# A change to a kernel

A Trainium2 kernel in raw Bass. Each change is traced through the code before it is run; then its result is given, and at the end why.

## The inputs

From the reference program:

~~~python
kernel_name = 'mk_prb_d1_jaxref_r4_6a2564'
_drawn_inputs = setup_inputs
def setup_inputs(seed: int=0):
    np.random.seed(seed)
    _w = jnp.asarray
    def _L0_attn_setup():
        import jax, jax.numpy as jnp
        import numpy as np
        B, T, D = (2, 512, 256)
        H, W = (16, 64)
        HD = D // H
        key = jax.random.key(seed)
        ks = jax.random.split(key, 5)
        s = 0.02
        return {'x': jax.random.normal(ks[0], (B, T, D), dtype=jnp.float32), 'Wqkv': jax.random.normal(ks[1], (3 * D, D), dtype=jnp.float32) * s, 'bqkv': jax.random.normal(ks[2], (3 * D,), dtype=jnp.float32) * s, 'Wo': jax.random.normal(ks[3], (D, D), dtype=jnp.float32) * s, 'bo': jax.random.normal(ks[4], (D,), dtype=jnp.float32) * s}
    _L0_attn_in = _L0_attn_setup()
    def _L0_ffn_setup():
        import jax, jax.numpy as jnp
        import numpy as np
        DIM = 256
        HIDDEN = 768
        SCALE = 1.0 / 127.0
        def _dequant(w_int, dtype):
            return w_int.astype(dtype) * jnp.asarray(SCALE, dtype)
        key = jax.random.key(seed)
        k_x, k_g, k_u, k_d = jax.random.split(key, 4)
        x = jax.random.normal(k_x, (4, 512, DIM), dtype=jnp.float32)
        w_gate = jax.random.randint(k_g, (HIDDEN, DIM), -127, 128, dtype=jnp.int32)
        w_up = jax.random.randint(k_u, (HIDDEN, DIM), -127, 128, dtype=jnp.int32)
        w_down = jax.random.randint(k_d, (DIM, HIDDEN), -127, 128, dtype=jnp.int32)
        return {'x': x, 'w_gate': w_gate, 'w_up': w_up, 'w_down': w_down}
    _L0_ffn_in = _L0_ffn_setup()
    _d = {'L0_attn_x': _L0_attn_in['x'], 'L0_attn_Wqkv': _L0_attn_in['Wqkv'], 'L0_attn_bqkv': _L0_attn_in['bqkv'], 'L0_attn_Wo': _L0_attn_in['Wo'], 'L0_attn_bo': _L0_attn_in['bo'], 'L0_ffn_w_gate': _L0_ffn_in['w_gate'], 'L0_ffn_w_up': _L0_ffn_in['w_up'], 'L0_ffn_w_down': _L0_ffn_in['w_down']}
    _x0 = _d['L0_attn_x']
    _d['L0_attn_x'] = jax.random.normal(jax.random.fold_in(jax.random.key(seed), 1), (1, 4096, 256), dtype=_x0.dtype)
    del _x0
    return _d
def setup_inputs(seed=0):
    import zlib
    import numpy as np
    out = dict(_drawn_inputs(seed))
    spreads = {}
    factors = {'L0_attn_Wqkv': 64.0, 'L0_attn_bqkv': 64.0, 'L0_attn_Wo': 64.0, 'L0_attn_bo': 64.0}
    for name, (base, spread) in spreads.items():
        noise = np.random.default_rng([zlib.crc32(name.encode()), seed]).standard_normal(out[name].shape)
        drawn = base * np.exp(spread * noise) if base else spread * noise
        out[name] = jnp.asarray(drawn.astype(out[name].dtype))
    for name, factor in factors.items():
        out[name] = (out[name] * factor).astype(out[name].dtype)
    return out
~~~

## The kernel

This version passes the check below. Parts that the changes do not touch are left out, as marked.

~~~python
from contextlib import ExitStack
import numpy as np
import concourse.bass as bass
from concourse import mybir
ALU = mybir.AluOpType
ACT = mybir.ActivationFunctionType
AX = mybir.AxisListType
F32 = mybir.dt.float32
F32R = mybir.dt.float32r
BF16 = mybir.dt.bfloat16
I32 = mybir.dt.int32
P = 128
T, D, HID = 4096, 256, 768
H, HD, W = 16, 16, 64
CH = 256
NC = T // CH
TPC = CH // P
KT = D // P
HT = HID // P
NQ = 4
QH = H // NQ
ROWS = 6 * HD + 1
VALID = 6 * HD
AUG = 112
SELR = W + 3 * H
NEG = -1.0e38
EPS = 1e-5
QSCALE = 1.0 / float(np.sqrt(HD))
WSCALE = 1.0 / 127.0
VW = HD + 1
PRODUCTS = ((0, 0), (0, 1), (0, 2), (1, 0), (1, 1), (2, 0))
GROUPS = ((0, 3, 0), (3, 2, 1), (5, 1, 2))
WQKV, WO, WG = 0, KT * 6, KT * 6 + KT * 2
WU = WG + KT * HT
WD = WU + KT * HT
NBLK = WD + HT * 2
def head_of(g):
    return 8 * (g % 2) + g // 2
def window_mask():
    r, s = np.arange(W)[:, None], np.arange(2 * W)[None, :]
    outside = ((s < W) & (s <= r)) | ((s >= W) & (s - W > r))
    return np.where(outside, NEG, 0.0).astype(np.float32)
def shape_constants():
# ... lines 44 to 53 left out
    return {
# ... lines 55 to 57 left out
        "mask4": np.tile(mask[:, None, :], (1, QH, 1)).astype(bf),
# ... lines 59 to 61 left out
def layer_program(nc, x, Wqkv, bqkv, Wo, bo, w_gate, w_up, w_down,
# ... lines 63 to 68 left out
    scratch = nc.dram_tensor("qk_parts_dram", (2, 2, 3, P, 2 * CH), BF16, kind="Internal").ap()
    with ExitStack() as ctx:
        def sb(name, shape, dt):
            return ctx.enter_context(nc.sbuf_tensor(name, shape, dt))
        def sem(name):
            return ctx.enter_context(nc.semaphore(name))
        def bank(name, dt=F32, n=512):
            return ctx.enter_context(nc.psum_tensor(name, [P, n], dt))
# ... lines 77 to 79 left out
        ps_d = [bank(f"ps_d{i}") for i in range(2)]
# ... lines 81 to 109 left out
        xT_hi = sb("xT_hi", [P, 2, KT, CH], F32R)
        xT_lo = sb("xT_lo", [P, 2, KT, CH], F32R)
# ... lines 112 to 114 left out
        v_f = sb("v_f", [P, TPC * D], F32)
# ... lines 116 to 140 left out
        def pairs(ap):
            return ap.bitcast(F32)
# ... lines 143 to 146 left out
        NAUG = len(aug_fills)
        fills = [(v_win[W:P, 1, 1, :, 1, :, 0:HD], 0.0)]
        fills += [(v_win[:, b, j, part, :, :, HD:VW], (1.0, 0.0)[part]) for part in range(2) for b in range(2) for j in range(TPC)]
        NSET = len(first_fills) + len(fills)
# ... lines 151 to 171 left out
        s_xhi = sem("s_xhi")
        s_xlo = sem("s_xlo")
        s_xbo = sem("s_xbo")
        s_proj = sem("s_proj")
        s_qkf = sem("s_qkf")
# ... lines 177 to 180 left out
        s_vf = sem("s_vf")
# ... lines 182 to 199 left out
        s_gu = sem("s_gu")
        s_tanh = sem("s_tanh")
        s_gt = sem("s_gt")
        s_hf = sem("s_hf")
# ... lines 204 to 209 left out
        s_res = sem("s_res")
        s_done = [sem(f"s_done{i}") for i in range(2)]
        NCONST = 7
        QA, KA, VA = 16 * 3, 16 * 4, 16 * 3
        def wait(eng, s, count):
            if not isinstance(count, int) or count > 0:
                eng.wait_ge(s, count)
        def value(eng, count):
            if isinstance(count, int):
                return count
            register = eng.alloc_register(f"count{nc.next_id()}")
            eng.reg_mov(register, count)
            return eng.snap(register, min_val=0)
        def sweep(eng, step):
            step(0, 0)
            step(1, 1)
            with eng.Fori(1, NC // 2 - 1) as i:
                step(2 * i, 0)
                step(2 * i + 1, 1)
            step(NC - 2, 0)
            step(NC - 1, 1)
        def is_last(c, n=1):
            return isinstance(c, int) and c >= NC - n
        def is_first(c):
            return isinstance(c, int) and c == 0
        def hidden_bank(m):
            return 1 if m in (2, 3) else 0
        def slot_ahead(c, b, k):
            n = k + NQ + 1
            tile = TPC * c + n // NQ
            j = n // NQ
            if isinstance(c, int) and tile >= TPC * NC:
                return None
            return tile, j % TPC, (b if j < TPC else 1 - b), n % NQ
        max_cols_T = ps_s[1][:].bitcast(BF16)[0:SELR, 0:P]
        block = ctx.enter_context(nc.Block())
        @block.sync
        def _(sp):
# ... lines 248 to 273 left out
            def store_parts(c, b, which):
                split, aug = value(sp, 2 * c + which + 1), value(sp, (QA * c, KA * c - 16)[which])
                sp.wait_ge(s_qkmid, split)
                sp.wait_ge(s_qklo, split)
                wait(sp, (s_qaug, s_kaug)[which], aug)
                sp.dma_start(scratch[b, which].rearrange("a p n -> p a n"), qk_parts[:, which]).then_inc(s_store[which], 16)
# ... lines 280 to 298 left out
            def step(c, b):
                c0, c1 = value(sp, c), value(sp, c + 1)
                if not is_last(c, 2):
                    sp.wait_ge(s_xbo, c1)
                    sp.wait_ge(s_xn, c1)
                    sp.dma_start(x_in[:, b], x_c[c + 2]).then_inc(s_xin[b], 16)
                if not is_last(c):
                    lay_out_qk(c + 1, 1 - b)
                    lay_out_v(c + 1, 1 - b)
                if not is_first(c):
                    sp.wait_ge(s_res, c0)
                    sp.dma_start(out_c[c - 1], out_rows[:, 1 - b].rearrange("p (j d) -> p j d", j=TPC)) \
                        .then_inc(s_done[1 - b], 16)
                if not is_last(c, 2):
                    store_parts(c + 2, b, 0)
# ... lines 314 to 318 left out
            sweep(sp, step)
            sp.wait_ge(s_res, NC)
            sp.dma_start(out_c[NC - 1], out_rows[:, 1].rearrange("p (j d) -> p j d", j=TPC)).then_inc(s_done[1], 16)
            sp.wait_ge(s_done[0], 16 * (NC // 2))
            sp.wait_ge(s_done[1], 16 * (NC // 2))
        @block.tensor
        def _(pe):
            def dense(dst, stat_hi, stat_lo, mov_hi, mov_lo, first, last):
                pairs = [(stat_hi, mov_hi), (stat_lo, mov_hi), (stat_hi, mov_lo)]
                pairs = [(a, m) for a, m in pairs if a is not None and m is not None]
                for n, (a, m) in enumerate(pairs):
                    mm = pe.matmul(dst, a, m, start=first and n == 0, stop=last and n == len(pairs) - 1,
                                   skip_group_check=True)
                return mm
            def weight_blocks():
                blocks = [(raw_qkv[:, o, k * P:(k + 1) * P], 0) for k in range(KT) for o in range(6)]
                blocks += [(raw_o[:, o, k * P:(k + 1) * P], 1) for k in range(KT) for o in range(2)]
                for n in range(2):
                    src = raw_f[:, n].rearrange("p (o d) -> p o d", o=HT)
                    blocks += [(src[:, o, k * P:(k + 1) * P], 2 + n) for k in range(KT) for o in range(HT)]
                src = raw_f[:, 2].rearrange("p (o d) -> p o d", o=2)
                blocks += [(src[:, o, k * P:(k + 1) * P], 4) for k in range(HT) for o in range(2)]
                return blocks
            blocks = weight_blocks()
            def transpose_weights(n):
                for i in range(4):
                    src, come = blocks[4 * n + i]
                    if come < 2:
                        pe.wait_ge(s_raw[come], 16)
                    else:
                        pe.wait_ge(s_int, come - 1)
                    dst = ps_d[n % 2][:, i * P:(i + 1) * P]
                    if 4 * n + i < 6 * KT and (4 * n + i) % 6 < 4:
                        dst = dst.rearrange("p (d h) -> p h d", d=HD)
                        src = src.rearrange("p (a n) -> p a n", a=1)
                    mm = pe.transpose(dst, src, identity[:])
                mm.then_inc(s_wT, 1)
            def transpose_x(c, bank=0):
                pe.wait_ge(s_xn, c + 1)
                for k in range(KT):
                    for j in range(TPC):
                        mm = pe.transpose(ps_d[bank][:, k * CH + j * P:k * CH + (j + 1) * P],
                                          xn[:, j, k * P:(k + 1) * P], identity[:])
                mm.then_inc(s_xT, 1)
            def project(c, b, q_or_k, bank):
                for m in range(2):
                    for k in range(KT):
                        blk = WQKV + k * 6 + 2 * q_or_k + m
                        mm = dense(ps_d[bank][:, m * CH:(m + 1) * CH], w_hi[:, blk], w_lo[:, blk],
                                   xT_hi[:, b, k], xT_lo[:, b, k], k == 0, k == KT - 1)
                mm.then_inc(s_proj, 1)
            def project_v(c, b):
                for j in range(TPC):
                    for k in range(KT):
                        blk = WQKV + k * 6 + 4
                        tok = slice(j * P, (j + 1) * P)
                        mm = dense(ps_d[0][:, j * D:(j + 1) * D], xT_hi[:, b, k, tok], xT_lo[:, b, k, tok],
                                   w_hi[:, blk:blk + 2].rearrange("p a n -> p (a n)"),
                                   w_lo[:, blk:blk + 2].rearrange("p a n -> p (a n)"), k == 0, k == KT - 1)
                mm.then_inc(s_proj, 1)
            def transpose_y(c):
                pe.wait_ge(s_y, 4 * (c + 1))
                for k in range(KT):
                    for j in range(TPC):
                        mm = pe.transpose(ps_d[1][:, k * CH + j * P:k * CH + (j + 1) * P],
                                          y[:, j, k * P:(k + 1) * P], identity[:])
                mm.then_inc(s_yT, 1)
            def output(c, b, j, exact):
                dst = ps_d[1][:, j * D:(j + 1) * D]
                for k in range(KT):
                    tok = slice(k * CH + j * P, k * CH + (j + 1) * P)
                    blk = WO + k * 2
                    dense(dst, yT_hi[:, tok], yT_lo[:, tok],
                          w_hi[:, blk:blk + 2].rearrange("p a n -> p (a n)"),
                          w_lo[:, blk:blk + 2].rearrange("p a n -> p (a n)"), k == 0, False)
                for k in range(HT):
                    blk = WD + k * 2
                    tok = slice(j * P, (j + 1) * P)
                    mm = dense(dst, h_hi[:, b, k, tok], h_lo[:, b, k, tok],
                               w_hi[:, blk:blk + 2].rearrange("p a n -> p (a n)"),
                               None if exact else w_lo[:, blk:blk + 2].rearrange("p a n -> p (a n)"),
                               False, k == HT - 1)
                if j == TPC - 1:
                    mm.then_inc(s_out, 1)
            def gate_up(c, b, m, exact):
                for n, first in enumerate((WG, WU)):
                    for k in range(KT):
                        blk = first + k * HT + m
                        mm = dense(ps_d[hidden_bank(m)][:, n * CH:(n + 1) * CH], w_hi[:, blk],
                                   None if exact else w_lo[:, blk], xT_hi[:, b, k], xT_lo[:, b, k],
                                   k == 0, k == KT - 1)
                mm.then_inc(s_gu, 1)
            def scores_by_query(t, j, b, u):
                n = NQ * t + u
                wait(pe, s_max, n - 1)
                pe.matmul(ps_s[u % 2][:], pair_eye[:], mask_quad[:], start=True, stop=False, skip_group_check=True)
                for i in range(QH):
                    g = QH * u + i
                    for half in range(2):
                        tok = j * P + half * W
                        mm = pe.matmul(ps_s[u % 2][half * W:(half + 1) * W, i * P:(i + 1) * P],
                                       q_aug[b][0:ROWS, g // 2, g % 2, tok:tok + W],
                                       k_aug[b][0:ROWS, g // 2, g % 2, tok:tok + P],
                                       start=False, stop=(i == QH - 1), skip_group_check=True)
                mm.then_inc(s_s, 1)
            def transpose_max(t):
                pe.wait_ge(s_nm, 5 * (t + 1))
                pe.transpose(max_cols_T, max_cols[:], identity_b[:]).then_inc(s_mT, 1)
            def scores_by_key(t, j, b, u):
                n = NQ * t + u
                wait(pe, s_exp, n - 1)
                for i in range(QH):
# ... lines 431 to 433 left out
                    for half in range(2):
                        tok = j * P + half * W
                        mm = pe.matmul(ps_t[u % 2][:, i * P + half * W:i * P + (half + 1) * W],
                                       k_aug[b][0:ROWS, g // 2, g % 2, tok:tok + P],
                                       q_aug[b][0:ROWS, g // 2, g % 2, tok:tok + W],
                                       start=False, stop=True, skip_group_check=True)
                mm.then_inc(s_t, 1)
            def weighted_v(t, j, b, u):
                n = NQ * t + u
                pe.wait_ge(s_phi, n + 1)
                pe.wait_ge(s_plo, n + 1)
                wait(pe, s_y, 2 * t - 1 + u // 2)
                dst = ps_y[u // 2]
                for i in range(QH):
                    g = QH * u + i
                    col = (g % 8) * 2 * VW
                    o = dst[:, col:col + 2 * VW].rearrange("p (a v) -> p a v", a=2)
                    hi, lo = p_hi[:, u % 2, i * P:(i + 1) * P], p_lo[:, u % 2, i * P:(i + 1) * P]
                    v_hi, v_lo = v_win[:, b, j, 0, :, head_of(g)], v_win[:, b, j, 1, :, head_of(g)]
                    pe.matmul(o, hi, v_hi, start=True, stop=False, skip_group_check=True)
                    pe.matmul(o, hi, v_lo, start=False, stop=False, skip_group_check=True)
                    mm = pe.matmul(o, lo, v_hi, start=False, stop=True, skip_group_check=True)
                mm.then_inc(s_pv, 1)
            def fillers(c, b, k, exact):
                nb = 1 - b
                if k == 0:
                    if not is_last(c):
                        pe.wait_ge(s_hf, HT * c + 2)
                        project_v(c + 1, nb)
                elif k == 1:
                    pe.wait_ge(s_hf, HT * c + 3)
                    gate_up(c, b, 3, exact)
                elif k == 2:
                    if not is_last(c):
                        pe.wait_ge(s_vf, c + 2)
                    gate_up(c, b, 4, exact)
                    if not is_first(c):
                        pe.wait_ge(s_hf, HT * c + 4)
                        transpose_y(c - 1)
                elif k == 3:
                    transpose_max(TPC * c + 1)
                    pe.wait_ge(s_hf, HT * c + 5)
                    gate_up(c, b, 5, exact)
                    if not is_first(c):
                        pe.wait_ge(s_yhi, c)
                        pe.wait_ge(s_ylo, c)
                        pe.wait_ge(s_hhi, HT * c)
                        pe.wait_ge(s_hlo, HT * c)
                        output(c - 1, nb, 0, exact)
                elif k == 4:
                    if not is_last(c, 2):
                        pe.wait_ge(s_hf, HT * c + 6)
                        transpose_x(c + 2)
                    if not is_first(c):
                        output(c - 1, nb, 1, exact)
                elif k == 5 and not is_last(c):
                    if not is_last(c, 2):
                        if is_first(c):
                            pe.wait_ge(s_hf, 4)
                        else:
                            pe.wait_ge(s_res, c)
                        pe.wait_ge(s_xhi, c + 3)
                        pe.wait_ge(s_xlo, c + 3)
                        project(c + 2, b, 0, bank=1)
                    else:
                        pe.wait_ge(s_hf, HT * c + 6)
                    gate_up(c + 1, nb, 0, exact)
                elif k == 6 and not is_last(c):
                    if not is_last(c, 2):
                        pe.wait_ge(s_qkf, 4 * c + 10)
                        project(c + 2, b, 1, bank=1)
                    pe.wait_ge(s_hf, HT * c + 7)
                    gate_up(c + 1, nb, 1, exact)
                elif k == 7 and not is_last(c):
                    transpose_max(TPC * c + 2)
                    if not is_last(c, 2):
                        pe.wait_ge(s_qkf, 4 * c + 12)
                    else:
                        pe.wait_ge(s_res, c)
                    gate_up(c + 1, nb, 2, exact)
            def step(c, b, exact):
                for k in range(TPC * NQ):
                    j, u = k // NQ, k % NQ
                    t = TPC * c + j
                    ahead = slot_ahead(c, b, k)
                    if u == 0:
                        pe.wait_ge(s_mrow, t + 1)
                    if ahead is not None:
                        if k == NQ - 1:
                            pe.wait_ge(s_qaug, QA * (c + 2))
                            pe.wait_ge(s_kaug, KA * (c + 2) - 16)
                        scores_by_query(*ahead)
                    scores_by_key(t, j, b, u)
                    fillers(c, b, k, exact)
                    if k == 1:
                        pe.wait_ge(s_vwin, VA * (c + 1))
                    if k > 0:
                        before = k - 1
                        weighted_v(TPC * c + before // NQ, before // NQ, b, before % NQ)
                    elif not is_first(c):
                        weighted_v(t - 1, 1, 1 - b, NQ - 1)
            def all_steps(exact):
                gate_up(0, 0, 0, exact)
                pe.wait_ge(s_hf, 1)
                gate_up(0, 0, 1, exact)
                gate_up(0, 0, 2, exact)
                sweep(pe, lambda c, b: step(c, b, exact))
                weighted_v(2 * NC - 1, 1, 1, NQ - 1)
                pe.wait_ge(s_hf, HT * NC)
                transpose_y(NC - 1)
                pe.wait_ge(s_yhi, NC)
                pe.wait_ge(s_ylo, NC)
                pe.wait_ge(s_hhi, HT * NC)
                pe.wait_ge(s_hlo, HT * NC)
                for j in range(TPC):
                    output(NC - 1, 1, j, exact)
            pe.wait_ge(s_ident, 16)
            for n in range(3):
# ... lines 552 to 555 left out
            pe.transpose(ps_t[1][:, 0:4], bqk_rows_dh[:], identity[0:4, 0:4]).then_inc(s_bqT, 1)
            pe.wait_ge(s_wlo, 2)
            transpose_x(0, bank=1)
            pe.wait_ge(s_xhi, 1)
            pe.wait_ge(s_xlo, 1)
            pe.wait_ge(s_wlo, 3)
            project(0, 0, 0, bank=0)
            project(0, 0, 1, bank=1)
            pe.wait_ge(s_qkf, 2)
            project_v(0, 0)
            pe.wait_ge(s_qkf, 4)
            transpose_weights(3)
            pe.wait_ge(s_wlo, 4)
            transpose_x(1, bank=1)
            pe.wait_ge(s_vf, 1)
            pe.wait_ge(s_xhi, 2)
            pe.wait_ge(s_xlo, 2)
            project(1, 1, 0, bank=0)
            project(1, 1, 1, bank=1)
            for n in range(4, NBLK // 4):
                if n == 4:
                    pe.wait_ge(s_qkf, 6)
                elif n == 5:
                    pe.wait_ge(s_qkf, 8)
                pe.wait_ge(s_wlo, n - 1)
                transpose_weights(n)
            pe.wait_ge(s_const, 16 * NCONST)
            pe.wait_ge(s_qaug, QA)
            pe.wait_ge(s_kaug, KA - 16)
            pe.wait_ge(s_augset, NAUG)
            for u in range(NQ):
# ... lines 587 to 601 left out
        def _(act):
            def f32(ap):
                return ap.bitcast(F32)
            def normalise(c, b):
                act.wait_ge(s_ln, 4 * (c + 1))
                wait(act, s_xT, c)
                for j in range(TPC):
                    ins = act.activation(xn[:, j], x_in[:, b, j], ACT.Identity, scale=rstd[:, j:j + 1], bias=shift[:, j:j + 1])
                ins.then_inc(s_xn, 1)
            def x_high(c, b, bank=0):
                act.wait_ge(s_xT, c + 1)
                wait(act, s_gu, HT * (c - 1))
                act.activation(xT_hi[:, b].rearrange("p k t -> p (k t)"), ps_d[bank][:], ACT.Copy).then_inc(s_xhi, 1)
            def qk_out(c, which, bank):
                act.wait_ge(s_proj, 3 * c + which + 1)
                wait(act, s_qklo, 2 * (c - 1) + which + 1)
                wait(act, s_store[which], 16 * c)
                for dst, signal in ((qk_parts[:, which, 0], s_qkhi), (qk_f[:, which], s_qkf)):
                    for m in range(2):
                        bias = bq_scaled[:, m:m + 1] if which == 0 else bqk[:, 2 + m:3 + m]
                        act.activation(dst[:, m * CH:(m + 1) * CH], ps_d[bank][:, m * CH:(m + 1) * CH],
                                       ACT.Identity, bias=bias, scale=(QSCALE, 1.0)[which]).then_inc(signal, 1)
            def y_high(c):
                act.wait_ge(s_yT, c + 1)
                wait(act, s_out, c)
                act.activation(yT_hi[:], ps_d[1][:], ACT.Copy).then_inc(s_yhi, 1)
            def exponentials(t, u):
                n = NQ * t + u
                act.wait_ge(s_t, n + 1)
                wait(act, s_plo, n - 1)
                act.activation(p_f[:, u % 2], ps_t[u % 2][:], ACT.Exp).then_inc(s_exp, 1)
            def p_high(t, u):
                n = NQ * t + u
                act.wait_ge(s_exp, n + 1)
                wait(act, s_pv, n - 1)
                act.activation(p_hi[:, u % 2], p_f[:, u % 2], ACT.Copy).then_inc(s_phi, 1)
            def gate_tanh(c, m):
                act.wait_ge(s_gu, HT * c + m + 1)
                wait(act, s_gt, HT * c + m - 1)
                src = ps_d[hidden_bank(m)]
                act.activation(tanh_g[:, m % 2], src[:, 0:CH], ACT.Tanh, scale=0.5 * WSCALE).then_inc(s_tanh, 1)
            def h_high(c, b, m):
                act.wait_ge(s_hf, HT * c + m + 1)
                wait(act, s_out, c - 1)
                act.activation(h_hi[:, b, m], h_f[:, m % 2], ACT.Copy).then_inc(s_hhi, 1)
            def max_out(t, j):
                act.wait_ge(s_mT, t + 1)
                wait(act, s_t, NQ * (t - 1))
                act.activation(max_rows[:, j], max_cols_T, ACT.Copy).then_inc(s_mrow, 1)
            def step(c, b):
                nb = 1 - b
                for k in range(TPC * NQ):
                    j, u = k // NQ, k % NQ
                    t = TPC * c + j
                    exponentials(t, u)
                    if u == NQ - 1 and not (is_last(c) and j == 1):
                        max_out(t + 1, 1 - j)
                    p_high(t, u)
                    if k in (0, 2, 3, 4):
                        h_high(c, b, (2, None, 3, 4, 5)[k])
                    elif k >= 6 and not is_last(c):
                        h_high(c + 1, nb, k - 6)
                    if 1 <= k < 4:
                        gate_tanh(c, k + 2)
                    if k == 2 and not is_first(c):
                        y_high(c - 1)
                    elif k == 3 and not is_last(c, 2):
                        normalise(c + 2, b)
                    elif k == 4 and not is_last(c, 2):
                        x_high(c + 2, b)
                    elif k == 5 and not is_last(c, 2):
                        qk_out(c + 2, 0, bank=1)
                    elif k == 6 and not is_last(c, 2):
                        qk_out(c + 2, 1, bank=1)
                    if k >= 5 and not is_last(c):
                        gate_tanh(c + 1, k - 5)
            def weights_high(n):
                act.wait_ge(s_wT, n + 1)
                act.activation(w_hi[:, 4 * n:4 * n + 4].rearrange("p a n -> p (a n)"), ps_d[n % 2][:],
                               ACT.Copy).then_inc(s_whi, 1)
            normalise(0, 0)
            act.wait_ge(s_bqin, 16)
            act.activation(bqk_rows_dh[:].rearrange("m (d h) -> m d h", d=HD), bqk_in[:].rearrange("m (h d) -> m d h", d=HD),
                           ACT.Copy).then_inc(s_bqr, 1)
            for n in range(3):
# ... lines 687 to 691 left out
            act.wait_ge(s_bq, 2)
            qk_out(0, 0, bank=0)
            qk_out(0, 1, bank=1)
            weights_high(3)
            normalise(1, 1)
            x_high(1, 1, bank=1)
            qk_out(1, 0, bank=0)
            qk_out(1, 1, bank=1)
            for n in range(4, NBLK // 4):
                weights_high(n)
# ... lines 702 to 713 left out
        def _(dve):
            def f32(ap):
                return ap.bitcast(F32)
            def moments(c, b):
                dve.wait_ge(s_xin[b], 16 * ((c - b) // 2 + 1) if isinstance(c, int) else 8 * (c - b) + 16)
                wait(dve, s_ln, 4 * c)
                for j in range(TPC):
                    ins = dve.bn_stats(stats[:, j], x_in[:, b, j])
                ins.then_inc(s_stats, 1)
            def mean_and_variance(c):
                for j in range(TPC):
                    ins = dve.bn_aggr(meanvar[:, j], stats[:, j])
                ins.then_inc(s_mv, 1)
            def x_low(c, b, bank=0):
                dve.wait_ge(s_xhi, c + 1)
                dve.tensor_tensor(xT_lo[:, b].rearrange("p k t -> p (k t)"), ps_d[bank][:],
                                  f32(xT_hi[:, b].rearrange("p k t -> p (k t)")), ALU.subtract).then_inc(s_xlo, 1)
            def qk_middle(c, which):
                dve.wait_ge(s_qkr, 2 * c + which + 1)
                dve.tensor_copy(qk_parts[:, which, 1], qk_f[:, which]).then_inc(s_qkmid, 1)
            def v_out(c):
                dve.wait_ge(s_proj, 3 * c + 3)
                if is_first(c):
                    dve.wait_ge(s_const, 16 * NCONST)
                wait(dve, s_vlo, c)
                dve.tensor_tensor(v_f[:].rearrange("p (j n) -> p j n", j=TPC), ps_d[0][:].rearrange("p (j n) -> p j n", j=TPC),
                                  bv[:].rearrange("p (a n) -> p a n", a=1).to_broadcast([P, TPC, D]), ALU.add).then_inc(s_vf, 1)
            def v_high(c, b):
                dve.wait_ge(s_vf, c + 1)
                wait(dve, s_pv, 8 * (c - 1))
                wait(dve, s_vwin, VA * c)
                dve.tensor_copy(v_win[:, b, :, 0, 1, :, 0:HD], v_f[:].rearrange("p (j h d) -> p j h d", j=TPC, h=H)).then_inc(s_vhi, 1)
            def y_low(c):
                dve.wait_ge(s_yhi, c + 1)
                dve.tensor_tensor(yT_lo[:], ps_d[1][:], f32(yT_hi[:]), ALU.subtract).then_inc(s_ylo, 1)
            def residual(c, b):
                dve.wait_ge(s_out, c + 1)
                dve.wait_ge(s_xbo, c + 1)
                wait(dve, s_done[b], 16 * ((c - b) // 2) if isinstance(c, int) else 8 * (c - b))
                dve.tensor_tensor(out_rows[:, b], ps_d[1][:], x_bo[:, b].rearrange("p j d -> p (j d)"), ALU.add).then_inc(s_res, 1)
            def maxima(t, j, u):
                n = NQ * t + u
                dve.wait_ge(s_s, n + 1)
                if u == 0:
                    wait(dve, s_nm, 5 * (t - 1))
                dve.tensor_reduce(row_max[:, j, QH * u:QH * u + QH], ps_s[u % 2][:].rearrange("p (h s) -> p h s", h=QH),
                                  AX.X, ALU.max).then_inc(s_max, 1)
            def p_low(t, u):
                n = NQ * t + u
                dve.wait_ge(s_phi, n + 1)
                dve.tensor_tensor(p_lo[:, u % 2], p_f[:, u % 2], p_hi[:, u % 2], ALU.subtract).then_inc(s_plo, 1)
            def hidden(c, m):
                dve.wait_ge(s_tanh, HT * c + m + 1)
                src = ps_d[hidden_bank(m)]
                dve.scalar_tensor_tensor(tanh_g[:, m % 2], tanh_g[:, m % 2], 1.0, src[:, 0:CH], ALU.add, ALU.mult).then_inc(s_gt, 1)
                dve.wait_ge(s_gt, HT * c + m + 1)
                wait(dve, s_hhi, HT * c + m - 1)
                wait(dve, s_hlo, HT * c + m - 1)
                dve.scalar_tensor_tensor(h_f[:, m % 2], tanh_g[:, m % 2], 0.5 * WSCALE ** 3, src[:, CH:2 * CH],
                                         ALU.mult, ALU.mult).then_inc(s_hf, 1)
            def normalise_y(c, t, j, n8):
                dve.wait_ge(s_pv, NQ * t + 2 * n8 + 2)
                if n8 == 0 and j == 0:
                    wait(dve, s_yT, c)
                v = ps_y[n8][:, 0:8 * 2 * VW].rearrange("p (h m a v) -> p h m a v", h=4, m=2, a=2)
                for half in range(2):
                    rows = slice(half * W, (half + 1) * W)
                    ins = dve.reciprocal(recip[rows, n8].rearrange("p (h m) -> p h m", m=2), v[rows, :, :, half, HD])
                ins.then_inc(s_rec, 1)
                dve.wait_ge(s_rec, 2 * t + n8 + 1)
                for half in range(2):
                    rows = slice(half * W, (half + 1) * W)
                    dst = y[rows, j].rearrange("p (m h d) -> p h m d", m=2, h=8)[:, 4 * n8:4 * n8 + 4]
                    r = recip[rows, n8].rearrange("p (h m a) -> p h m a", m=2, a=1).to_broadcast([W, 4, 2, HD])
                    ins = dve.tensor_tensor(dst, v[rows, :, :, half, 0:HD], r, ALU.mult)
                ins.then_inc(s_y, 1)
            def step(c, b):
                nb = 1 - b
                for k in range(TPC * NQ):
                    j, u = k // NQ, k % NQ
                    t = TPC * c + j
                    if k > 0:
                        p_low(TPC * c + (k - 1) // NQ, (k - 1) % NQ)
                    elif not is_first(c):
                        p_low(t - 1, NQ - 1)
                    ahead = slot_ahead(c, b, k)
                    if ahead is not None:
                        maxima(ahead[0], ahead[1], ahead[3])
                    if k == 1 and not is_first(c):
                        normalise_y(c - 1, t - 1, 1, 1)
                    elif k in (3, 7):
                        normalise_y(c, t, j, 0)
                    elif k == 5:
                        normalise_y(c, t - 1, 0, 1)
                    if k == 0:
                        if not is_last(c):
                            v_out(c + 1)
                        if not is_last(c, 2):
                            moments(c + 2, b)
                    elif k == 1:
                        if not is_last(c, 2):
                            dve.wait_ge(s_stats, c + 3)
                        hidden(c, 3)
                        if not is_last(c, 2):
                            mean_and_variance(c + 2)
                        if not is_last(c):
                            v_high(c + 1, nb)
                    elif k == 2:
                        hidden(c, 4)
                        if not is_first(c):
                            y_low(c - 1)
                    elif k == 3:
                        hidden(c, 5)
                    elif k == 4:
                        if not is_last(c, 2):
                            x_low(c + 2, b)
                        if not is_first(c):
                            residual(c - 1, nb)
                    elif k >= 6 and not is_last(c, 2):
                        qk_middle(c + 2, k - 6)
                    if k >= 5 and not is_last(c):
                        hidden(c + 1, k - 5)
            def weights_low(n):
                dve.wait_ge(s_whi, n + 1)
                span = slice(4 * n, 4 * n + 4)
                dve.tensor_tensor(w_lo[:, span].rearrange("p a n -> p (a n)"), ps_d[n % 2][:],
                                  f32(w_hi[:, span].rearrange("p a n -> p (a n)")), ALU.subtract).then_inc(s_wlo, 1)
            moments(0, 0)
            dve.wait_ge(s_stats, 1)
            mean_and_variance(0)
            for n in range(3):
                weights_low(n)
            x_low(0, 0, bank=1)
            moments(1, 1)
            qk_middle(0, 0)
            dve.wait_ge(s_stats, 2)
            qk_middle(0, 1)
            mean_and_variance(1)
            weights_low(3)
            dve.wait_ge(s_set, NSET)
            v_out(0)
            v_high(0, 0)
            x_low(1, 1, bank=1)
            for which in range(2):
                qk_middle(1, which)
            for n in range(3):
                dve.wait_ge(s_raw[2 + n], 16)
                dve.tensor_copy(raw_f[:, n], raw_i[:, n]).then_inc(s_int, 1)
            for n in range(4, NBLK // 4):
                weights_low(n)
            for u in range(NQ):
                maxima(0, 0, u)
            maxima(1, 1, 0)
            dve.wait_ge(s_restps, 1)
            dve.tensor_copy(rest_total[:], ps_t[0][0:1, 0:1]).then_inc(s_rest, 1)
            hidden(0, 0)
            hidden(0, 1)
            hidden(0, 2)
            sweep(dve, step)
            p_low(2 * NC - 1, NQ - 1)
            normalise_y(NC - 1, 2 * NC - 1, 1, 1)
            y_low(NC - 1)
            residual(NC - 1, 1)
        @block.gpsimd
        def _(pool):
            def scale_and_shift(c, b):
                pool.wait_ge(s_mv, c + 1)
                wait(pool, s_xn, c)
                pool.tensor_tensor(var_eps[:], meanvar[:, :, 1], eps[:], ALU.add).then_inc(s_ln, 1)
                pool.tensor_tensor(neg_mean[:], meanvar[:, :, 0], minus_one[:, 0:TPC], ALU.mult).then_inc(s_ln, 1)
                pool.wait_ge(s_ln, 4 * c + 2)
                pool.tensor_tensor(rstd[:], var_eps[:], minus_half[:], ALU.pow).then_inc(s_ln, 1)
                pool.wait_ge(s_ln, 4 * c + 3)
                pool.tensor_tensor(shift[:], neg_mean[:], rstd[:], ALU.mult).then_inc(s_ln, 1)
            def qk_rest(c, which):
                pool.wait_ge(s_qkhi, 4 * c + 2 * which + 2)
                pool.wait_ge(s_qkf, 4 * c + 2 * which + 2)
                pool.tensor_tensor(qk_f[:, which], qk_f[:, which], qk_parts[:, which, 0], ALU.subtract).then_inc(s_qkr, 1)
            def qk_low(c, which):
                pool.wait_ge(s_qkmid, 2 * c + which + 1)
                pool.tensor_tensor(qk_parts[:, which, 2], qk_f[:, which], qk_parts[:, which, 1], ALU.subtract).then_inc(s_qklo, 1)
            def v_low(c, b):
                pool.wait_ge(s_vhi, c + 1)
                pool.tensor_tensor(v_win[:, b, :, 1, 1, :, 0:HD], v_f[:].rearrange("p (j h d) -> p j h d", j=TPC, h=H),
                                   v_win[:, b, :, 0, 1, :, 0:HD], ALU.subtract).then_inc(s_vlo, 1)
            def add_bo(c, b):
                pool.wait_ge(s_xin[b], 16 * ((c - b) // 2 + 1) if isinstance(c, int) else 8 * (c - b) + 16)
                wait(pool, s_res, c - 1)
                pool.tensor_tensor(x_bo[:, b], x_in[:, b],
                                   bo_rows[:].rearrange("p (a n) -> p a n", a=1).to_broadcast([P, TPC, D]), ALU.add).then_inc(s_xbo, 1)
            def h_low(c, b, m):
                pool.wait_ge(s_hhi, HT * c + m + 1)
                pool.tensor_tensor(h_lo[:, b, m], h_f[:, m % 2], h_hi[:, b, m].bitcast(F32), ALU.subtract).then_inc(s_hlo, 1)
            def max_parts(t, j):
                base = 5 * t
                pool.wait_ge(s_max, NQ * (t + 1))
                wait(pool, s_mT, t)
                parts = [max_cols[:, W + H * n:W + H * (n + 1)] for n in range(3)]
                pool.tensor_tensor(neg_max[:], row_max[:, j], minus_one[:], ALU.mult).then_inc(s_nm, 1)
                pool.tensor_tensor(parts[0], row_max[:, j], minus_one[:], ALU.mult).then_inc(s_nm, 1)
                pool.wait_ge(s_nm, base + 2)
                pool.tensor_tensor(neg_max_rest[:], neg_max[:], parts[0], ALU.subtract).then_inc(s_nm, 1)
                pool.wait_ge(s_nm, base + 3)
                pool.tensor_tensor(parts[1], neg_max_rest[:], one[:], ALU.mult).then_inc(s_nm, 1)
                pool.wait_ge(s_nm, base + 4)
                pool.tensor_tensor(parts[2], neg_max_rest[:], parts[1], ALU.subtract).then_inc(s_nm, 1)
            def step(c, b):
                h_low(c, b, 2)
                if not is_last(c, 2):
                    scale_and_shift(c + 2, b)
                max_parts(TPC * c + 1, 1)
                h_low(c, b, 3)
                if not is_last(c):
                    v_low(c + 1, 1 - b)
                h_low(c, b, 4)
                h_low(c, b, 5)
                if not is_last(c):
                    add_bo(c + 1, 1 - b)
                if not is_last(c, 2):
                    qk_rest(c + 2, 0)
                if not is_last(c):
                    max_parts(TPC * c + 2, 0)
                    if not is_last(c, 2):
                        qk_low(c + 2, 0)
                        qk_rest(c + 2, 1)
                    h_low(c + 1, 1 - b, 0)
                    if not is_last(c, 2):
                        qk_low(c + 2, 1)
                    h_low(c + 1, 1 - b, 1)
            def fill(n, tile, first_value):
                wait(pool, s_set, n)
                pool.memset(tile, first_value).then_inc(s_set, 1)
            for n, (tile, first_value) in enumerate(first_fills):
                fill(n, tile, first_value)
            pool.wait_ge(s_set, len(first_fills))
            scale_and_shift(0, 0)
            pool.wait_ge(s_ln, 4)
# ... lines 951 to 956 left out
            pool.wait_ge(s_augset, 4)
            qk_rest(0, 0)
            qk_rest(0, 1)
            qk_low(0, 0)
            qk_low(0, 1)
            scale_and_shift(1, 1)
            v_low(0, 0)
# ... lines 964 to 978 left out
_INS = ["L0_attn_x", "L0_attn_Wqkv", "L0_attn_bqkv", "L0_attn_Wo", "L0_attn_bo",
        "L0_ffn_w_gate", "L0_ffn_w_up", "L0_ffn_w_down"]
def kernel(**inputs):
# ... lines 982 to 986 left out
    for name, a in named.items():
        arrays[f"in_{name}"] = a
        args.append(nc.dram_tensor(f"in_{name}", a.shape, mybir.dt.from_np(a.dtype), kind="ExternalInput").ap())
    out = nc.dram_tensor("out_rows_dram", (1, T, D), F32, kind="ExternalOutput").ap()
# ... lines 991 to 994 left out
~~~

## The check

Each version is built for the chip and then run in the instruction-level simulator with its race detector on. The run must end, and the outputs must be finite and agree with the reference within bounds. A version can fail by a data race, a semaphore race, a deadlock, NaN or inf, wrong values, a read of memory that it has not written, or a refusal by the build. The simulator fills memory that was never written with NaN and refuses most reads of bytes that still belong to an earlier tile.

## Change 1, to the kernel above

~~~diff
--- before.py
+++ after.py
@@ -233,7 +233,7 @@
         def is_first(c):
             return isinstance(c, int) and c == 0
         def hidden_bank(m):
-            return 1 if m in (2, 3) else 0
+            return 1 if m in (1, 3) else 0
         def slot_ahead(c, b, k):
             n = k + NQ + 1
             tile = TPC * c + n // NQ
@@ -367,12 +367,12 @@
                         mm = dense(ps_d[bank][:, m * CH:(m + 1) * CH], w_hi[:, blk], w_lo[:, blk],
                                    xT_hi[:, b, k], xT_lo[:, b, k], k == 0, k == KT - 1)
                 mm.then_inc(s_proj, 1)
-            def project_v(c, b):
+            def project_v(c, b, bank=1):
                 for j in range(TPC):
                     for k in range(KT):
                         blk = WQKV + k * 6 + 4
                         tok = slice(j * P, (j + 1) * P)
-                        mm = dense(ps_d[0][:, j * D:(j + 1) * D], xT_hi[:, b, k, tok], xT_lo[:, b, k, tok],
+                        mm = dense(ps_d[bank][:, j * D:(j + 1) * D], xT_hi[:, b, k, tok], xT_lo[:, b, k, tok],
                                    w_hi[:, blk:blk + 2].rearrange("p a n -> p (a n)"),
                                    w_lo[:, blk:blk + 2].rearrange("p a n -> p (a n)"), k == 0, k == KT - 1)
                 mm.then_inc(s_proj, 1)
@@ -458,59 +458,61 @@
                 nb = 1 - b
                 if k == 0:
                     if not is_last(c):
+                        pe.wait_ge(s_vf, c + 2)
+                    else:
                         pe.wait_ge(s_hf, HT * c + 2)
-                        project_v(c + 1, nb)
+                    gate_up(c, b, 3, exact)
                 elif k == 1:
                     pe.wait_ge(s_hf, HT * c + 3)
-                    gate_up(c, b, 3, exact)
+                    gate_up(c, b, 4, exact)
                 elif k == 2:
-                    if not is_last(c):
-                        pe.wait_ge(s_vf, c + 2)
-                    gate_up(c, b, 4, exact)
                     if not is_first(c):
                         pe.wait_ge(s_hf, HT * c + 4)
                         transpose_y(c - 1)
+                    pe.wait_ge(s_hf, HT * c + 5)
+                    gate_up(c, b, 5, exact)
                 elif k == 3:
                     transpose_max(TPC * c + 1)
-                    pe.wait_ge(s_hf, HT * c + 5)
-                    gate_up(c, b, 5, exact)
                     if not is_first(c):
                         pe.wait_ge(s_yhi, c)
                         pe.wait_ge(s_ylo, c)
                         pe.wait_ge(s_hhi, HT * c)
                         pe.wait_ge(s_hlo, HT * c)
                         output(c - 1, nb, 0, exact)
-                elif k == 4:
                     if not is_last(c, 2):
                         pe.wait_ge(s_hf, HT * c + 6)
                         transpose_x(c + 2)
+                elif k == 4:
                     if not is_first(c):
                         output(c - 1, nb, 1, exact)
+                    if not is_last(c, 2):
+                        pe.wait_ge(s_xhi, c + 3)
+                        pe.wait_ge(s_xlo, c + 3)
+                        project(c + 2, b, 0, bank=0)
                 elif k == 5 and not is_last(c):
                     if not is_last(c, 2):
                         if is_first(c):
                             pe.wait_ge(s_hf, 4)
                         else:
                             pe.wait_ge(s_res, c)
-                        pe.wait_ge(s_xhi, c + 3)
-                        pe.wait_ge(s_xlo, c + 3)
-                        project(c + 2, b, 0, bank=1)
+                        project(c + 2, b, 1, bank=1)
+                        pe.wait_ge(s_qkf, 4 * c + 10)
                     else:
                         pe.wait_ge(s_hf, HT * c + 6)
                     gate_up(c + 1, nb, 0, exact)
                 elif k == 6 and not is_last(c):
                     if not is_last(c, 2):
-                        pe.wait_ge(s_qkf, 4 * c + 10)
-                        project(c + 2, b, 1, bank=1)
-                    pe.wait_ge(s_hf, HT * c + 7)
+                        pe.wait_ge(s_qkf, 4 * c + 12)
+                    else:
+                        pe.wait_ge(s_res, c)
                     gate_up(c + 1, nb, 1, exact)
                 elif k == 7 and not is_last(c):
                     transpose_max(TPC * c + 2)
+                    pe.wait_ge(s_hf, HT * c + 7)
+                    gate_up(c + 1, nb, 2, exact)
                     if not is_last(c, 2):
-                        pe.wait_ge(s_qkf, 4 * c + 12)
-                    else:
-                        pe.wait_ge(s_res, c)
-                    gate_up(c + 1, nb, 2, exact)
+                        pe.wait_ge(s_hf, HT * c + 8)
+                        project_v(c + 2, b)
             def step(c, b, exact):
                 for k in range(TPC * NQ):
                     j, u = k // NQ, k % NQ
@@ -534,8 +536,8 @@
                         weighted_v(t - 1, 1, 1 - b, NQ - 1)
             def all_steps(exact):
                 gate_up(0, 0, 0, exact)
+                gate_up(0, 0, 1, exact)
                 pe.wait_ge(s_hf, 1)
-                gate_up(0, 0, 1, exact)
                 gate_up(0, 0, 2, exact)
                 sweep(pe, lambda c, b: step(c, b, exact))
                 weighted_v(2 * NC - 1, 1, 1, NQ - 1)
@@ -562,7 +564,7 @@
             project(0, 0, 0, bank=0)
             project(0, 0, 1, bank=1)
             pe.wait_ge(s_qkf, 2)
-            project_v(0, 0)
+            project_v(0, 0, bank=0)
             pe.wait_ge(s_qkf, 4)
             transpose_weights(3)
             pe.wait_ge(s_wlo, 4)
@@ -572,9 +574,11 @@
             pe.wait_ge(s_xlo, 2)
             project(1, 1, 0, bank=0)
             project(1, 1, 1, bank=1)
+            pe.wait_ge(s_qkf, 6)
+            project_v(1, 1, bank=0)
             for n in range(4, NBLK // 4):
                 if n == 4:
-                    pe.wait_ge(s_qkf, 6)
+                    pe.wait_ge(s_vf, 2)
                 elif n == 5:
                     pe.wait_ge(s_qkf, 8)
                 pe.wait_ge(s_wlo, n - 1)
@@ -657,24 +661,22 @@
                     if u == NQ - 1 and not (is_last(c) and j == 1):
                         max_out(t + 1, 1 - j)
                     p_high(t, u)
-                    if k in (0, 2, 3, 4):
-                        h_high(c, b, (2, None, 3, 4, 5)[k])
+                    if k < 4:
+                        h_high(c, b, k + 2)
                     elif k >= 6 and not is_last(c):
                         h_high(c + 1, nb, k - 6)
-                    if 1 <= k < 4:
-                        gate_tanh(c, k + 2)
                     if k == 2 and not is_first(c):
                         y_high(c - 1)
+                    elif k in (4, 5) and not is_last(c, 2):
+                        qk_out(c + 2, k - 4, bank=k - 4)
+                    if k < 3:
+                        gate_tanh(c, k + 3)
+                    elif k >= 5 and not is_last(c):
+                        gate_tanh(c + 1, k - 5)
+                    if k == 2 and not is_last(c, 2):
+                        normalise(c + 2, b)
                     elif k == 3 and not is_last(c, 2):
-                        normalise(c + 2, b)
-                    elif k == 4 and not is_last(c, 2):
                         x_high(c + 2, b)
-                    elif k == 5 and not is_last(c, 2):
-                        qk_out(c + 2, 0, bank=1)
-                    elif k == 6 and not is_last(c, 2):
-                        qk_out(c + 2, 1, bank=1)
-                    if k >= 5 and not is_last(c):
-                        gate_tanh(c + 1, k - 5)
             def weights_high(n):
                 act.wait_ge(s_wT, n + 1)
                 act.activation(w_hi[:, 4 * n:4 * n + 4].rearrange("p a n -> p (a n)"), ps_d[n % 2][:],
@@ -731,12 +733,12 @@
             def qk_middle(c, which):
                 dve.wait_ge(s_qkr, 2 * c + which + 1)
                 dve.tensor_copy(qk_parts[:, which, 1], qk_f[:, which]).then_inc(s_qkmid, 1)
-            def v_out(c):
+            def v_out(c, bank=1):
                 dve.wait_ge(s_proj, 3 * c + 3)
                 if is_first(c):
                     dve.wait_ge(s_const, 16 * NCONST)
                 wait(dve, s_vlo, c)
-                dve.tensor_tensor(v_f[:].rearrange("p (j n) -> p j n", j=TPC), ps_d[0][:].rearrange("p (j n) -> p j n", j=TPC),
+                dve.tensor_tensor(v_f[:].rearrange("p (j n) -> p j n", j=TPC), ps_d[bank][:].rearrange("p (j n) -> p j n", j=TPC),
                                   bv[:].rearrange("p (a n) -> p a n", a=1).to_broadcast([P, TPC, D]), ALU.add).then_inc(s_vf, 1)
             def v_high(c, b):
                 dve.wait_ge(s_vf, c + 1)
@@ -806,33 +808,31 @@
                     elif k == 5:
                         normalise_y(c, t - 1, 0, 1)
                     if k == 0:
-                        if not is_last(c):
-                            v_out(c + 1)
+                        hidden(c, 3)
                         if not is_last(c, 2):
                             moments(c + 2, b)
                     elif k == 1:
                         if not is_last(c, 2):
                             dve.wait_ge(s_stats, c + 3)
-                        hidden(c, 3)
+                        hidden(c, 4)
                         if not is_last(c, 2):
                             mean_and_variance(c + 2)
                         if not is_last(c):
                             v_high(c + 1, nb)
                     elif k == 2:
-                        hidden(c, 4)
                         if not is_first(c):
                             y_low(c - 1)
-                    elif k == 3:
                         hidden(c, 5)
-                    elif k == 4:
-                        if not is_last(c, 2):
-                            x_low(c + 2, b)
-                        if not is_first(c):
-                            residual(c - 1, nb)
-                    elif k >= 6 and not is_last(c, 2):
-                        qk_middle(c + 2, k - 6)
-                    if k >= 5 and not is_last(c):
+                    elif k == 3 and not is_last(c, 2):
+                        x_low(c + 2, b)
+                    elif k == 4 and not is_first(c):
+                        residual(c - 1, nb)
+                    elif k >= 5 and not is_last(c):
                         hidden(c + 1, k - 5)
+                    if k in (5, 6) and not is_last(c, 2):
+                        qk_middle(c + 2, k - 5)
+                    elif k == 7 and not is_last(c, 2):
+                        v_out(c + 2)
             def weights_low(n):
                 dve.wait_ge(s_whi, n + 1)
                 span = slice(4 * n, 4 * n + 4)
@@ -851,11 +851,12 @@
             mean_and_variance(1)
             weights_low(3)
             dve.wait_ge(s_set, NSET)
-            v_out(0)
+            v_out(0, bank=0)
             v_high(0, 0)
             x_low(1, 1, bank=1)
             for which in range(2):
                 qk_middle(1, which)
+            v_out(1, bank=0)
             for n in range(3):
                 dve.wait_ge(s_raw[2 + n], 16)
                 dve.tensor_copy(raw_f[:, n], raw_i[:, n]).then_inc(s_int, 1)
@@ -927,18 +928,19 @@
                     v_low(c + 1, 1 - b)
                 h_low(c, b, 4)
                 h_low(c, b, 5)
+                if not is_last(c, 2):
+                    qk_rest(c + 2, 0)
                 if not is_last(c):
                     add_bo(c + 1, 1 - b)
                 if not is_last(c, 2):
-                    qk_rest(c + 2, 0)
+                    qk_low(c + 2, 0)
+                    qk_rest(c + 2, 1)
                 if not is_last(c):
                     max_parts(TPC * c + 2, 0)
-                    if not is_last(c, 2):
-                        qk_low(c + 2, 0)
-                        qk_rest(c + 2, 1)
+                if not is_last(c, 2):
+                    qk_low(c + 2, 1)
+                if not is_last(c):
                     h_low(c + 1, 1 - b, 0)
-                    if not is_last(c, 2):
-                        qk_low(c + 2, 1)
                     h_low(c + 1, 1 - b, 1)
             def fill(n, tile, first_value):
                 wait(pool, s_set, n)
~~~

### Trace

1. The hunks in order.
 - `hidden_bank`: m=1 moves to bank 1 and m=2 to bank 0, so odd m below 4 use bank 1; m=0,2,4,5 use bank 0.
 - `project_v` gains `bank=1`.
 - `fillers`: gate_up 3, 4 and 5 move to k=0, 1, 2; transpose_x to k=3; project Q to k=4 in bank 0; project K to k=5 in bank 1; project_v(c+2) to k=7 in bank 1.
 - `all_steps`: gate_up(0,0,1) goes ahead of the `s_hf` wait.
 - PE prologue: project_v(0) in bank 0, a new project_v(1,1) in bank 0 after `s_qkf` 6, and n==4 waits `s_vf` 2.
 - ACT step: h_high, gate_tanh, qk_out, normalise and x_high are moved.
 - DVE: `v_out` gains a bank, and the step is reordered.
 - Pool: qk_rest, qk_low, add_bo and max_parts are reordered.

2. PE steady-state banks, middle c, even b. Before k=0, bank 1 holds V(c+1), from k=7 of c-1; bank 0 holds gate_up(c,2). At k=0, `wait_ge(s_vf, c + 2)` means V(c+1) was read by v_out, since v_out(n) raises `s_vf` to n+1. gate_up(c,3) then writes bank 1. Had gate 1 been read from bank 1? project_v waited `s_hf` HT*(c-1)+8 = HT*c+2, hidden(c,1). Closed.

3. k=1: `s_hf` HT*c+3 is hidden(c,2), and gate 4 goes to bank 0. k=2: HT*c+4 frees bank 1 for transpose_y(c-1); HT*c+5 frees bank 0 for gate 5. k=3: the output waits `s_yhi`, `s_ylo`, so bank 1 is free. transpose_x at HT*c+6 frees bank 0. k=4: output j=1, then project Q after `s_xhi`, `s_xlo` c+3, bank 0. k=5: `s_res` c frees bank 1 from residual(c-1); project K writes it; `s_qkf` 4c+10 frees bank 0 (Q of c+2 ends at 4(c+2)+2). gate_up(c+1,0) follows in bank 0. k=6: `s_qkf` 4c+12 frees bank 1 for gate 1. k=7: HT*c+7 is hidden(c+1,0), bank 0, gate 2. HT*c+8 is hidden(c+1,1), bank 1, project_v(c+2). All bank reuses close.

4. First trip, c=0. At k=0 `s_vf` 2 was already met in the prologue. Is gate 1 read before gate_up(0,3) overwrites bank 1? In `all_steps` gate_up(0,0,0) writes bank 0, gate_up(0,0,1) bank 1, and `s_hf` 1 precedes gate 2 in bank 0. Then comes fillers(0,0,0): c=0 is not last, so the only wait is `s_vf` 2. There was no project_v at k=7 before this trip to wait for hidden(0,1), so step 2's closure does not apply here.

5. Which other waits might hold PE back before gate_up(0,0,3)? In step(0,0) k=0, the PE waits `s_mrow` 1. ahead has n=5, so tile 1, u=1, and scores_by_query waits `s_max` 4*1+1-1=4. scores_by_key(0) has no positive `s_exp` count. `s_mrow` 1 is raised by max_out(0), which on ACT needs `s_mT` 1 from the first transpose_max. Its place is in left-out lines, though the DVE prologue shows maxima(0,0,u) and maxima(1,1,0) before hidden(0,0). `s_max` 4 is met by the DVE's maxima(0,0,3); even 5 lies before hidden(0,1). `s_mrow` follows maxima through the pool and ACT.

6. Is hidden(0,1) thus unordered with gate_up(0,0,3)? DVE order: `hidden(0, 0)`, `hidden(0, 1)`, `hidden(0, 2)`, then the sweep. `s_hf` 1 only orders hidden(0,0). gate_up(0,0,3) writes `ps_d[1]` through both 256-column halves. hidden(0,1) reads columns 0:CH and then CH:2*CH, and ACT's gate_tanh(0,1) reads 0:CH. The needed count is `s_hf` 2. The old code had `pe.wait_ge(s_hf, HT * c + 2)` at k=0 for every c except the last; the change puts it under `else`. Does any ACT signal the PE waited on transitively follow hidden(0,1)? Left-out PE lines around the first scores precede all_steps' gates, by the printed order of the prologue. The `s_mrow` 1 producer may be ordered before or after the ACT's gate_tanh(0,0..2), in left-out lines 702-713. gate_tanh(0,1) needs `s_gt` only from 0, and gate_tanh(0,2) waits `s_gt` 1. Even with max_out last on ACT, it would follow gate_tanh(0,2), whose waits are `s_gu` 3 and `s_gt` 1, plus perhaps the prologue's h_high(0,·).

7. Could the hidden prologue carry the order? h_high(0,0,0) and h_high(0,0,1) must be in those left-out ACT lines, since the step starts with m=2 at k=0. h_high(0,0,1) waits `s_hf` 2. If max_out(0,0) came after it, `s_mrow` would cover it, but the PE at k=0 needs `s_mrow` 1 only, and transpose_max(0) is ready early. The more natural place is before the gates. A second route: beyond `s_mrow` 1, scores_by_key(0,..) at k=0 needs no ACT event. project_v(1) of the old code at this place needed the same bank 0 protection with its explicit wait of HT*c+2; there m=1 was bank 0. Printed lines provide no order for gate_up(0,0,3).

8. Timing of that gap: after gate 2 is issued, PE runs four query scores of tile 1 and eight key products, then overwrites. gate_up(0,0,1) was issued before `s_hf` 1, so hidden(0,1) starts about when hidden(0,0) ends, if tanh 1 is done. It may finish in time, but a detector that works from semaphores would still flag the pair.

9. The last trips. c=NC-2: k=7 has no project_v; k=5 waits HT*c+6 (hidden(c,5), bank 0) and k=6 `s_res` c, bank 1. gate 1 sits in bank 1. Then c=NC-1, k=0 waits HT*c+2, and gate 3 is covered. The `else` thus treats exactly the case with no project_v before; c=0 is the other such case, with no counterpart.

10. Other buffers. xT slot: x_high(c+2) at k=3 waits `s_gu` HT*(c+1), meaning gate 5 of c, issued at k=2; project_v(c) from slot b is older on the PE. v_f: v_out(c+2) at k=7 waits `s_vlo` c+2, v_low(c+1), mid step c. v_high(c+1) at k=1 waits `s_vf` c+2. In the prologue v_out(1) waits `s_vlo` 1; the pool's printed order has `v_low(0, 0)` after scale_and_shift(1,1), both independent of it. `s_proj` order Q, K, V per chunk holds with 3c+3.

11. Deadlock check. DVE k=5: hidden(c+1,0) needs gate_up(c+1,0) after `s_qkf` 4c+10; ACT gives qk_out Q at k=4. qk_middle(c+2,0) needs pool qk_rest, placed before add_bo. ACT k=5 qk_out K waits project K, which needs residual at DVE k=4. Pool max_parts waits `s_max` 4(2c+3): maxima at k=6 of DVE. Its neighbours qk_low(0) and qk_rest(1) depend on DVE k=5 and ACT k=5. DVE k=6 qk_middle(1) needs qk_rest(1), before max_parts in the pool. hidden(c+1,2) at DVE k=7 needs `s_hhi` and `s_hlo` HT*(c+1)+1, h_low(c+1,0), reached after qk_low(c+2,1). No cycle.

12. Weighing: the ring of banks is covered in steady state and at the end. The uncovered access is the first, gate_up(0,0,3) against hidden(0,1) and gate_tanh(0,1) on `ps_d[1]`, where only left-out ACT prologue lines could supply an order. The forecast is a data race in PSUM at the first step; wrong values would be secondary.

Verdict before the run: it fails with a data race (chance of passing: 27 in 100).

### Result

The version failed with a data race.

~~~text
PsumBankConflict: PSUM bank conflict (core 0): PE WRITE(ps_d1) and the earlier Activation READ(ps_d1) both use PSUM bank 7, partitions 0-31, and nothing orders them: the earlier instruction is Activation instruction #43 and engine PE is only synchronized with Activation instructions through #41.
Prior Instruction I-6558 : ACT Activation wait:S[s_gu]>=2 out=[dt.float32@tanh_g_set+256:[[512, 128], [1, 256]]] in=[dt.float32@ps_d1_set:[[512, 128], [1, 256]], 0, 0.003937007874015748, 0] func=ActivationFunctionType.Tanh  update:S[s_tanh]++1
Current Instruction I-721 :  PE Matmult wait:S[s_vf]>=2 out=[dt.float32@ps_d1_set:[[512, 128], [1, 256]]] in=[dt.float32r@xT_hi_set:[[1024, 128], [1, 256]], dt.float32r@w_hi_set+2432:[[6656, 128], [1, 128]]] start_tensor_calc=True stop_tensor_calc=False tile_size=(128, 128) tile_position=(0, 0) 
~~~

## Trying a fix

Step 6 found it: PE's `s_vf` 2 belongs to `gate_up(0,0,3)`; Activation #43, waiting `s_gu` 2, is `gate_tanh(0,1)`; PE knows only #41. The repair must supply `s_hf` 2 for `c=0`; taking that wait out of `else` suffices. Other printed bank hand-overs are covered.

~~~diff
--- before.py
+++ after.py
@@ -460,6 +460,5 @@
                     if not is_last(c):
                         pe.wait_ge(s_vf, c + 2)
-                    else:
-                        pe.wait_ge(s_hf, HT * c + 2)
+                    pe.wait_ge(s_hf, HT * c + 2)
                     gate_up(c, b, 3, exact)
                 elif k == 1:
~~~

`s_hf` 2 comes from `hidden(0,1)`, which has waited for `s_tanh` 2 and read both halves of `ps_d[1]`, so it orders both readers before gate 3. Later trips already imply that count through `project_v`. No cycle arises: `hidden(0,1)` precedes the DVE sweep and needs only gate 1, issued earlier. The remaining risk is a second race hidden behind the first, perhaps through left-out lines; the printed hand-overs close, so passing is likely. Chance of passing: 85 in 100.

The patched version passed the check.

The run confirms that `s_hf` 2 closes the race at `c=0`; the patched version was not run on a chip. It cures the fault and adds no new order in later trips. Gate 3 of the first trip can no longer overlap `hidden(0,1)`; nothing else of the change is given up. "Later trips already imply that count through `project_v`" is false of the last, where the changed code already waited directly.

## Why change 1 failed

Each overwrite of a PSUM bank needs an order after every reader of the earlier contents. Before the change, m=1 was in bank 0, and k=0 waited `s_hf` directly before `project_v` reused that bank. By the Trainium skill's PSUM page, a TensorE write overlapping a ScalarE read in one bank and quadrant raises `PSUM_COLLISION`, and colliding reads mostly get wrong data. A run on a chip can therefore go wrong when the two overlap.

The trace in hindsight. The forecast of a data race was right. Steps 4 and 6 decided it: the first trip has no earlier k=7, and the count it lacks is `s_hf` 2.

Step 8 miscounts with "four query scores of tile 1". `scores_by_query` issues one mask matmul and, for 4 heads times 2 halves, 8 score matmuls.

Steps 5 to 7 left open whether left-out ACT lines could carry the order through `s_mrow` 1; the message settles that they do not.

To carry over. When a change to a software pipeline replaces a direct wait by one inherited from the previous trip, check the first trip and every trip whose predecessor skips that wait: some wait, direct or through another engine, must still order each overwrite after the readers of the earlier contents on other engines.
